# A change to a kernel

A Trainium2 kernel in raw Bass. Each change is traced through the code before it is run; then its result is given, and at the end why.

## The inputs

From the reference program:

~~~python
kernel_name = 'mk_seq_preln_d1_jaxref_r8_ea6a46'
_drawn_inputs = setup_inputs
def setup_inputs(seed: int=0):
    np.random.seed(seed)
    _w = jnp.asarray
    def _L0_attn_setup():
        import jax, jax.numpy as jnp
        import numpy as np
        NQ, NKV, HD, SW = (32, 8, 64, 64)
        QM = NQ // NKV
        def _rope_tables(L):
            inv_freq = (1.0 / 1024.0) ** jnp.linspace(0.0, 1.0, HD // 4)
            inv_freq = jnp.concatenate([inv_freq, jnp.zeros(HD // 4)])
            theta = jnp.arange(L, dtype=jnp.float32)[:, None] * inv_freq[None, :]
            return (jnp.cos(theta), jnp.sin(theta))
        def _apply_rope(x, cos, sin):
            x1, x2 = jnp.split(x, 2, axis=-1)
            return jnp.concatenate([x1 * cos + x2 * sin, -x1 * sin + x2 * cos], axis=-1)
        key = jax.random.key(seed)
        k1, k2, k3 = jax.random.split(key, 3)
        B, L, D = (1, 256, 256)
        x = jax.random.normal(k1, (B, L, D), jnp.float32)
        W_qkv = jax.random.normal(k2, (D, (NQ + 2 * NKV) * HD), jnp.float32) * 0.02
        W_out = jax.random.normal(k3, (NQ * HD, D), jnp.float32) * 0.02
        s = jnp.zeros((1, NKV, QM), jnp.float32)
        return {'x': x, 'W_qkv': W_qkv, 'W_out': W_out, 's': s}
    _L0_attn_in = _L0_attn_setup()
    def _L0_ffn_setup():
        import math
        import jax, jax.numpy as jnp
        import numpy as np
        NUM_EXPERTS = 8
        TOP_K = 2
        CAP_FACTOR = 1.25
        D_MODEL = 256
        D_HIDDEN = 1024
        B, S = (4, 256)
        key = jax.random.key(seed)
        ks = jax.random.split(key, 6)
        x = jax.random.normal(ks[0], (B, S, D_MODEL), dtype=jnp.float32)
        gating_w = jax.random.normal(ks[1], (D_MODEL, NUM_EXPERTS), dtype=jnp.float32) * (1.0 / math.sqrt(D_MODEL))
        w1 = jax.random.normal(ks[2], (NUM_EXPERTS, D_MODEL, D_HIDDEN), dtype=jnp.float32) * (1.0 / math.sqrt(D_MODEL))
        b1 = jnp.zeros((NUM_EXPERTS, D_HIDDEN), dtype=jnp.float32)
        w2 = jax.random.normal(ks[3], (NUM_EXPERTS, D_HIDDEN, D_MODEL), dtype=jnp.float32) * (1.0 / math.sqrt(D_HIDDEN))
        b2 = jnp.zeros((NUM_EXPERTS, D_MODEL), dtype=jnp.float32)
        return {'x': x, 'gating_w': gating_w, 'w1': w1, 'b1': b1, 'w2': w2, 'b2': b2}
    _L0_ffn_in = _L0_ffn_setup()
    _d = {'L0_attn_x': _L0_attn_in['x'], 'L0_attn_W_qkv': _L0_attn_in['W_qkv'], 'L0_attn_W_out': _L0_attn_in['W_out'], 'L0_attn_s': _L0_attn_in['s'], 'L0_ffn_gating_w': _L0_ffn_in['gating_w'], 'L0_ffn_w1': _L0_ffn_in['w1'], 'L0_ffn_b1': _L0_ffn_in['b1'], 'L0_ffn_w2': _L0_ffn_in['w2'], 'L0_ffn_b2': _L0_ffn_in['b2']}
    _x0 = _d['L0_attn_x']
    _d['L0_attn_x'] = jax.random.normal(jax.random.fold_in(jax.random.key(seed), 1), (4, 512, 256), dtype=_x0.dtype)
    del _x0
    return _d
def setup_inputs(seed=0):
    import zlib
    import numpy as np
    out = dict(_drawn_inputs(seed))
    spreads = {'L0_attn_s': (0.0, 0.1), 'L0_ffn_b1': (0.0, 0.1), 'L0_ffn_b2': (0.0, 0.1)}
    factors = {}
    for name, (base, spread) in spreads.items():
        noise = np.random.default_rng([zlib.crc32(name.encode()), seed]).standard_normal(out[name].shape)
        drawn = base * np.exp(spread * noise) if base else spread * noise
        out[name] = jnp.asarray(drawn.astype(out[name].dtype))
    for name, factor in factors.items():
        out[name] = (out[name] * factor).astype(out[name].dtype)
    return out
~~~

## The kernel

This version passes the check below. Parts that the changes do not touch are left out, as marked.

~~~python
from contextlib import ExitStack
import concourse.bass as bass
from concourse import mybir
from concourse.alu_op_type import AluOpType as ALU
F32 = mybir.dt.float32
F32R = mybir.dt.float32r
U32 = mybir.dt.uint32
ACT = mybir.ActivationFunctionType
AX = mybir.AxisListType.X
P = 128
B, L, D = 4, 512, 256
T = B * L
TILES = T // P
TPB = L // P
KC = D // P
NKV, QM, HD = 8, 4, 64
NQ = NKV * QM
GROUPS = B * NKV
BAND = 64
GW = QM * HD + 2 * HD
RH = HD // 4
PAIRS = QM // 2
UNITS = QM * TPB
E, HID, CAP, TOPK = 8, 1024, 640, 2
HC = HID // P
SLOTT = CAP // P
HALF = CAP // 2
EPS = 1e-5
SCALE = HD ** -0.5
MASKED = -3.0e38
NOWHERE = 1.0e6
LAG = 4
RING = 8
def moe_layer(nc, x, w_qkv, w_out, sink, gate_w, w1, b1, w2, b2, rope, out):
# ... lines 35 to 58 stand in the diff
        before = sb("before", [P, P])
        ones = sb("ones", [P, P])
        iota8 = sb("iota8", [P, E])
# ... lines 62 to 71 left out
        placed = sb("placed", [P, E])
# ... lines 73 to 81 left out
        s_const = sem("s_const")
        s_x_in = [sem(f"s_x_in{b}") for b in range(B)]
        s_w0_in = sem("s_w0_in")
        s_wo_in = sem("s_wo_in")
        s_sink_in = sem("s_sink_in")
        s_weights_in = sem("s_weights_in")
# ... lines 88 to 95 left out
        s_ln = sem("s_ln")
        s_sink = sem("s_sink")
        s_denom = sem("s_denom")
        s_place = sem("s_place")
# ... lines 100 to 102 left out
        s_passed = sem("s_passed")
        s_var = sem("s_var")
# ... lines 105 to 112 stand in the diff
        s_split = sem("s_split")
        s_qk_turned = sem("s_qk_turned")
# ... lines 115 to 125 left out
        s_recip_sb = sem("s_recip_sb")
        s_pv = sem("s_pv")
        s_heads = sem("s_heads")
        s_y = sem("s_y")
        s_residual = sem("s_residual")
        s_zero_rows = sem("s_zero_rows")
# ... lines 132 to 156 left out
        s_hidden_lo = sem("s_hidden_lo")
        s_expert = sem("s_expert")
        s_expert_sb = sem("s_expert_sb")
        s_expert_out = sem("s_expert_out")
        s_gathered = [sem("s_gathered0"), sem("s_gathered1")]
# ... lines 162 to 174 stand in the diff
        sink_cur = sb("sink_cur", [P, 2, QM], c=actx)
        sink_neg = sb("sink_neg", [P, 2, QM], c=actx)
        qk_sb = [sb(f"qk_sb{i}", [P, GW - HD], c=actx) for i in range(2)]
        v_next = sb("v_next", [P, TPB, HD], c=actx)
        rot_a = sb("rot_a", [P, (QM + 1) * 2 * RH], c=actx)
        rot_b = sb("rot_b", [P, (QM + 1) * 2 * RH], c=actx)
        qk_split = [sb(f"qk_split{i}", [P, 6 * P], F32R, c=actx) for i in range(2)]
# ... lines 182 to 188 stand in the diff
        sink_arg = sb("sink_arg", [P, UNITS], c=actx)
        sink_exp = sb("sink_exp", [P, UNITS], c=actx)
# ... lines 191 to 198 stand in the diff
        w2_raw = sb("w2_raw", [P, HC, D], c=mctx)
        b1_rows = sb("b1_rows", [E * HC, P], c=mctx)
        b1_sb = sb("b1_sb", [P, E, HC], c=mctx)
# ... lines 202 to 222 left out
        def start_ahead(eng, name):
            for s in AHEAD[name]:
                eng.sem_inc(s, 1)
        def later(n):
            return not isinstance(n, int) or n > 0
        def plain(eng):
# ... lines 229 to 242 stand in the diff
                    step(n, g, j, int(nxt), b)
                if prev:
# ... lines 245 to 250 left out
        def all_periods(eng, step, route):
# ... lines 252 to 261 left out
            with eng.Fori(0, NKV // 2 - 2) as i:
                for k in range(2):
                    period(step, i * 2 + (GROUPS - NKV + 2 + k), k)
            period(step, GROUPS - 2, 0)
            period(step, GROUPS - 1, 1, nxt=False)
# ... lines 267 to 304 stand in the diff
            sp.wait_ge(s_residual, 2 * GROUPS + 1)
            sp.dma_start(b1_rows[:, :], b1.rearrange("e (c p) -> (e c) p", p=P)).then_inc(s_bias_in, 16)
# ... lines 307 to 309 left out
            sp.wait_ge(s_scattered, 16 * TILES * TOPK)
            def slots_in(e):
                sp.dma_start(slots[:, :, :], slot_rows[bass.ds(e * CAP, CAP), :]
                             .rearrange("(p j) d -> p j d", j=SLOTT)).then_inc(s_slots_in, 16)
# ... lines 314 to 339 left out
        def _(pool):
            start_ahead(pool, "pool")
            steps = [0]
            def own(ins):
                steps[0] += 1
                ins.then_inc(s_pool, 1)
                pool.wait_ge(s_pool, steps[0])
            own(nc.gpsimd.memset(identity[:, :], 0.0))
            nc.gpsimd.affine_select(out=identity[:, :], in_=identity[:, :], compare_op=ALU.not_equal, fill=1.0,
# ... lines 349 to 364 stand in the diff
                q = g * TPB + t
                pool.wait_ge(s_proj_out, q + 1)
                if later(q - 1):
                    pool.wait_ge(s_qk_turned, q - 1)
                src, dst = qk_sb[t % 2], qk_split[t % 2]
# ... lines 370 to 376 left out
                base = before_group + q * ROT_STEPS
# ... lines 378 to 402 left out
            def group(g, j, routed=None):
                for t in range(TPB):
                    split(g, t)
                    if routed is not None:
                        scatter(routed, t)
                keep_v(g, j)
            def scatter(b, t):
# ... lines 410 to 412 left out
                for k in range(TOPK):
                    c = t * TOPK + k
                    nc.gpsimd.indirect_dma_start(
                        slot_rows, bass.IndirectOffsetOnAxis(ap=scatter_idx[:, c:c + 1], axis=0),
                        xn2[:, t, :], None, bounds_check=E * CAP - 1, oob_is_err=False).then_inc(s_scattered, 16)
# ... lines 418 to 423 left out
            nc.gpsimd.affine_select(out=before[:, :], in_=before[:, :], compare_op=ALU.is_gt, fill=0.0, base=0,
# ... lines 425 to 436 stand in the diff
            with pool.Fori(0, NKV // 2 - 2) as i:
# ... lines 438 to 441 left out
            with pool.Fori(0, E) as e:
                pool.wait_ge(s_w1_hi, e + 1)
                nc.gpsimd.tensor_tensor(w1_lo[:, :, :], w1_raw[:, :, :], w1_hi[:, :, :].bitcast(F32),
                                        ALU.subtract).then_inc(s_w1_lo, 1)
                pool.wait_ge(s_w2_hi, e + 1)
                nc.gpsimd.tensor_tensor(w2_lo[:, :, :], w2_raw[:, :, :], w2_hi[:, :, :].bitcast(F32),
                                        ALU.subtract).then_inc(s_w2_lo, 1)
            pool.wait_ge(s_expert_out, 16 * E)
            for b in range(B):
                if later(b - 1):
                    pool.wait_ge(s_combined, b - 1)
                for c in range(TPB * TOPK):
                    n = b * TPB * TOPK + c
                    nc.gpsimd.indirect_dma_start(
                        gathered[b % 2][:, c, :], None, expert_rows,
# ... lines 457 to 471 stand in the diff
                if later(q - 1):
                    act.wait_ge(s_split, q - 1)
                if t == 0 and later(g):
                    act.wait_ge(s_v, g)
                nc.scalar.activation(qk_sb[t % 2][:, :], PROJ[:, 0:GW - HD], ACT.Copy)
                nc.scalar.activation(v_next[:, t, :], PROJ[:, GW - HD:GW], ACT.Copy).then_inc(s_proj_out, 1)
            def k_out(g, j, t):
                act.wait_ge(s_qk_turned, g * TPB + t + 1)
                nc.scalar.activation(k_st[j][:, :, t * P:(t + 1) * P],
                                     KTURN[:, 0:2 * P].rearrange("p (s q) -> p s q", s=2),
                                     ACT.Copy).then_inc(s_k_ready, 1)
            def act_step(n, g, j, follow, routed):
# ... lines 484 to 486 left out
                    k_out(g, j, QK_AT[n])
# ... lines 488 to 496 stand in the diff
                                         bias=neg_max[j][:, n:n + 1], scale=-1.0,
                                         accum_out=sums[j][:, n:n + 1]).then_inc(s_probs, 1)
                u = n - LAG
                if 0 <= u < UNITS and u % 2 == 1:
# ... lines 501 to 504 left out
                    nc.scalar.activation(probs_t[h][:, :, t * P:(t + 1) * P],
                                         TURN[1][:, :].rearrange("p (c q) -> p c q", c=TPB),
                                         ACT.Copy).then_inc(s_probs_t[1], 1)
                if n in SINK_AT:
                    p = SINK_AT[n]
# ... lines 510 to 531 stand in the diff
                    nc.scalar.activation(x2T[:, half * 4:half * 4 + 4, :],
                                         KTURN[:, :].rearrange("p (c q) -> p c q", c=4),
                                         ACT.Copy).then_inc(s_x2T, 1)
# ... lines 535 to 563 left out
            def relus(e, with_w2):
                act.wait_ge(s_b1, e + 2)
                for c in range(HC):
# ... lines 567 to 570 left out
                    for half in range(2):
                        ins = nc.scalar.activation(hidden[c % 2][:, half * HALF:(half + 1) * HALF],
# ... lines 573 to 584 left out
                relus(e, True)
# ... lines 586 to 620 stand in the diff
                                      QTURN[:, :].rearrange("p (h q) -> p h q", h=QM)).then_inc(s_q_ready, 1)
            def sinks(g, j):
                cols = sink_all[:, bass.ds((g % NKV) * QM, QM)]
                nc.vector.tensor_copy(sink_cur[:, j, :], cols).then_inc(s_sink, 1)
                nc.vector.tensor_scalar(sink_neg[:, j, :], cols, -1.0, None, ALU.mult).then_inc(s_sink, 1)
            def dve_step(n, g, j, follow, routed):
                if n == -1:
                    sinks(g, j)
                if 0 <= n < UNITS:
# ... lines 630 to 634 left out
                    if later(U - RING + 1):
# ... lines 636 to 642 stand in the diff
                    h, t = divmod(u, TPB)
# ... lines 644 to 657 left out
                if n in RECIP_AT:
# ... lines 659 to 664 left out
                    nc.vector.reciprocal(recip[:, 8 * p:8 * p + 8], denom[:, 8 * p:8 * p + 8]).then_inc(s_denom, 1)
# ... lines 666 to 668 left out
                    nc.vector.tensor_copy(recip_cols[:, :, :, :],
                                          recip[:, 8 * p:8 * p + 8].rearrange("p (h t) -> p t h", t=TPB)
                                          .unsqueeze(3).broadcast_to([P, TPB, 2, HD])).then_inc(s_recip, 1)
                if n in HEADS_AT:
                    p = HEADS_AT[n]
                    dve.wait_ge(s_pv, 2 * g + p + 1 + 1)
# ... lines 675 to 681 stand in the diff
                    if later(2 * g):
                        dve.wait_ge(s_residual, 2 * g + 1)
                    rows = x_sb[:, bass.ds((g // NKV) * TPB + 2 * half, 2), :]
                    nc.vector.tensor_tensor(rows, rows, PROJ[:, :].rearrange("p (t d) -> p t d", t=2),
# ... lines 686 to 708 stand in the diff
                    plain(dve)
                    ln(nc.vector.bn_stats(stats[:, t, :], x_sb[:, bass.ds(b * TPB + t, 1), :]
                                          .rearrange("p a d -> p (a d)")), 2 * t + 1)
# ... lines 712 to 727 stand in the diff
                        nc.vector.tensor_scalar(xn2[:, t, :],
                                                x_sb[:, bass.ds(b * TPB + t, 1), :].rearrange("p a d -> p (a d)"),
                                                mean_var[:, t, 0:1], rstd[:, t:t + 1],
                                                ALU.subtract, ALU.mult).then_inc(s_norm2, 1)
# ... lines 732 to 830 left out
            for b in range(B):
# ... lines 832 to 835 left out
                for t in range(TPB):
                    n = b * TPB + t
                    nc.vector.scalar_tensor_tensor(combined[i][:, t, :], gathered[i][:, 2 * t, :],
                                                   item_w[:, 2 * n:2 * n + 1], x_sb[:, n, :],
                                                   ALU.mult, ALU.add).then_inc(s_first, 1)
                dve.wait_ge(s_first, TPB * (b + 1))
                for t in range(TPB):
                    n = b * TPB + t
                    ins = nc.vector.scalar_tensor_tensor(combined[i][:, t, :], gathered[i][:, 2 * t + 1, :],
                                                         item_w[:, 2 * n + 1:2 * n + 2], combined[i][:, t, :],
                                                         ALU.mult, ALU.add)
                ins.then_inc(s_combined, 1)
        @block.tensor
# ... lines 849 to 870 stand in the diff
                    pe.wait_ge(s_proj_out, q)
# ... lines 872 to 880 stand in the diff
                pe.wait_ge(s_split, q + 1)
                if later(q):
                    pe.wait_ge(s_q_ready, q)
                    pe.wait_ge(s_k_ready, q)
                if t == 0 and later(2 * g - 2):
                    pe.wait_ge(s_recip_sb, 2 * g - 2)
                if t == 3 and later(2 * g - 1):
                    pe.wait_ge(s_recip_sb, 2 * g - 1)
                if t == 0 and routed is not None:
                    pe.wait_ge(s_x2T, routed * 2 + 2)
                src = qk_split[t % 2]
# ... lines 892 to 894 left out
                for s in range(2):
                    ins = nc.tensor.transpose(KTURN[:, s * P:(s + 1) * P].bitcast(F32R),
                                              src[:, (QM + s) * P:(QM + s + 1) * P], identity_r[:, :])
                ins.then_inc(s_qk_turned, 1)
            def pe_step(n, g, j, follow, routed):
# ... lines 900 to 934 left out
                if n in PV_AT:
# ... lines 936 to 944 left out
                    for hh in range(2):
                        ins = nc.tensor.matmul(OUT[hh * HD:(hh + 1) * HD, :], v_sb[j][:, c, :],
# ... lines 947 to 949 left out
                if n in Y_AT:
# ... lines 951 to 956 left out
                    for tt in range(2):
                        t = 2 * half + tt
                        for p in range(PAIRS):
                            ins = nc.tensor.matmul(
                                PROJ[:, tt * D:(tt + 1) * D], heads[p][:, t * P:(t + 1) * P],
                                wo_sb[:, bass.ds((g % NKV) * PAIRS + p, 1), :].rearrange("p a n -> p (a n)"),
                                start=(p == 0), stop=(p == PAIRS - 1))
# ... lines 964 to 983 stand in the diff
            def pe_route(r, b, last):
                if r in (3, 4):
# ... lines 986 to 989 left out
                    elif not last:
                        pe.wait_ge(s_k_ready, b * (NKV * TPB) + (NKV + 2) * TPB)
                    for m in range(2 * KC):
                        t, kc = 2 * half + m // KC, m % KC
                        ins = nc.tensor.transpose(KTURN[:, m * P:(m + 1) * P], xn2[:, t, kc * P:(kc + 1) * P],
                                                  identity[:, :])
                    ins.then_inc(s_norm2_turned, 1)
                if r == 6:
# ... lines 998 to 1000 left out
                    for t in range(TPB):
                        for kc in range(KC):
                            ins = nc.tensor.matmul(PROJ[:, t * E:(t + 1) * E], x2T[:, t * KC + kc, :],
# ... lines 1004 to 1023 left out
            def turn_slots(e):
# ... lines 1025 to 1028 left out
                for m in range(KC * SLOTT):
                    kc, s = divmod(m, SLOTT)
                    ins = nc.tensor.transpose(banks[m // 4][:, (m % 4) * P:(m % 4 + 1) * P],
                                              slots[:, s, kc * P:(kc + 1) * P], identity[:, :])
                    if m % 4 == 3 or m == KC * SLOTT - 1:
                        ins.then_inc(s_slots_turned, 1)
            W1X = [(w1_hi, slots_hi), (w1_hi, slots_lo), (w1_lo, slots_hi)]
            W2X = [(hidden_hi, w2_hi), (hidden_hi, w2_lo), (hidden_lo, w2_hi)]
            def to_hidden(e):
                pe.wait_ge(s_slots_lo, e * 3 + 3)
                pe.wait_ge(s_w1_lo, e + 1)
# ... lines 1040 to 1046 stand in the diff
                        for kc in range(KC):
                            for m, (w, a) in enumerate(W1X):
                                at = kc * CAP + half * HALF
                                ins = nc.tensor.matmul(banks[4 + 2 * (c % 2) + half][:, 0:HALF],
                                                       w[:, kc, c * P:(c + 1) * P], a[:, at:at + HALF],
                                                       start=(kc == 0 and m == 0), stop=(kc == KC - 1 and m == 2))
# ... lines 1053 to 1063 stand in the diff
                    ins.then_inc(s_expert, 1)
            turn_slots(0)
# ... lines 1066 to 1099 left out
~~~

## The check

Each version is built for the chip and then run in the instruction-level simulator with its race detector on. The run must end, and the outputs must be finite and agree with the reference within bounds. A version can fail by a data race, a semaphore race, a deadlock, NaN or inf, wrong values, a read of memory that it has not written, or a refusal by the build. The simulator fills memory that was never written with NaN and refuses most reads of bytes that still belong to an earlier tile.

## Change 1, to the kernel above

~~~diff
--- before.py
+++ after.py
@@ -35,24 +35,26 @@
     ctx = ExitStack()
     with ctx:
         slot_rows = nc.dram_tensor("slot_rows", (E * CAP, D), F32, kind="Internal").ap()
+        x_parts = nc.dram_tensor("x_parts", (B, P, 2 * KC * L), F32, kind="Internal").ap()
         expert_rows = nc.dram_tensor("expert_rows", (E * CAP, D), F32, kind="Internal").ap()
         def sem(name):
             return ctx.enter_context(nc.semaphore(name))
         def sb(name, shape, dt=F32, c=ctx):
             return c.enter_context(nc.sbuf_tensor(name, shape, dt))
         banks = [ctx.enter_context(nc.psum_tensor(f"bank{i}", [P, 512], F32)) for i in range(8)]
-        FFN2 = banks[4:8] + banks[3:4]
+        FFN2 = banks[3:8]
         SCORE, TURN = banks[0:2], banks[2:4]
         OUT, PROJ, QTURN, KTURN = banks[4], banks[5], banks[6], banks[7]
+        LN_TILES = TILES - TPB
         x_sb = sb("x_sb", [P, TILES, D])
         identity = sb("identity", [P, P])
-        stats = sb("stats", [P, TPB, 6])
-        mean_var = sb("mean_var", [P, TPB, 2])
-        var_eps = sb("var_eps", [P, TPB])
-        std = sb("std", [P, TPB])
-        rstd0 = sb("rstd0", [P, TPB])
-        newton = sb("newton", [P, TPB])
-        rstd = sb("rstd", [P, TPB])
+        stats = sb("stats", [P, LN_TILES, 6])
+        mean_var = sb("mean_var", [P, LN_TILES, 2])
+        var_eps = sb("var_eps", [P, LN_TILES])
+        std = sb("std", [P, LN_TILES])
+        rstd0 = sb("rstd0", [P, LN_TILES])
+        newton = sb("newton", [P, LN_TILES])
+        rstd = sb("rstd", [P, LN_TILES])
         gate_sb = sb("gate_sb", [P, KC, E])
         xn2 = sb("xn2", [P, TPB, D])
         x2T = sb("x2T", [P, TPB * KC, P])
@@ -105,8 +107,13 @@
         s_std = sem("s_std")
         s_norm = sem("s_norm")
         s_norm_turned = sem("s_norm_turned")
-        s_xT = sem("s_xT")
+        s_xT_hi = sem("s_xT_hi")
+        s_xT_lo = sem("s_xT_lo")
+        s_parts_out = sem("s_parts_out")
+        s_wq_hi = sem("s_wq_hi")
+        s_wq_lo = sem("s_wq_lo")
         s_xcur = sem("s_xcur")
+        s_batch = sem("s_batch")
         s_proj = sem("s_proj")
         s_proj_out = sem("s_proj_out")
         s_v = sem("s_v")
@@ -162,13 +169,12 @@
         s_combined = sem("s_combined")
         s_out = [sem("s_out0"), sem("s_out1")]
         actx = ExitStack()
-        xT = sb("xT", [P, KC, T - L], c=actx)
-        w_sb = sb("w_sb", [P, KC, NKV, GW], c=actx)
+        w_qkv_hi = sb("w_qkv_hi", [P, KC, NKV, GW], F32R, c=actx)
+        w_qkv_lo = sb("w_qkv_lo", [P, KC, NKV, GW], F32R, c=actx)
         wo_sb = sb("wo_sb", [P, NQ // 2, D], c=actx)
-        xcur = sb("xcur", [P, KC, L], c=actx)
-        xn = sb("xn", [P, 2, D], c=actx)
-        zeros = sb("zeros", [P, D], c=actx)
-        mask = sb("mask", [P, TPB, L], c=actx)
+        xcur = sb("xcur", [P, 2, KC, L], F32R, c=actx)
+        MASK_W = 2 * L - P
+        mask = sb("mask", [P, MASK_W], c=actx)
         rope_sb = sb("rope_sb", [P, TPB, 3, RH], c=actx)
         identity_r = sb("identity_r", [P, P], F32R, c=actx)
         sink_all = sb("sink_all", [P, NQ], c=actx)
@@ -182,7 +188,8 @@
         q_st = [sb(f"q_st{i}", [P, QM, L], F32R, c=actx) for i in range(2)]
         k_st = [sb(f"k_st{i}", [P, 2, L], F32R, c=actx) for i in range(2)]
         v_sb = [sb(f"v_sb{i}", [P, TPB, HD], c=actx) for i in range(2)]
-        probs = [sb(f"probs{i}", [P, L], c=actx) for i in range(RING)]
+        probs_ring = sb("probs_ring", [P, RING, L], c=actx)
+        probs = [probs_ring[:, i, :] for i in range(RING)]
         probs_t = [sb(f"probs_t{h}", [P, TPB, L], c=actx) for h in range(QM)]
         neg_max = [sb(f"neg_max{i}", [P, UNITS], c=actx) for i in range(2)]
         sums = [sb(f"sums{i}", [P, UNITS], c=actx) for i in range(2)]
@@ -191,8 +198,9 @@
         denom = sb("denom", [P, UNITS], c=actx)
         recip = sb("recip", [P, UNITS], c=actx)
         recip_cols = sb("recip_cols", [P, TPB, 2, HD], c=actx)
-        recip_sb = [sb(f"recip_sb{p}", [P, L], c=actx) for p in range(PAIRS)]
-        heads = [sb(f"heads{p}", [P, L], c=actx) for p in range(PAIRS)]
+        recip_sb = sb("recip_sb", [P, L], c=actx)
+        heads_sb = sb("heads_sb", [P, PAIRS, L], c=actx)
+        heads = [heads_sb[:, p, :] for p in range(PAIRS)]
         actx.close()
         mctx = ExitStack()
         w1_raw = sb("w1_raw", [P, KC, HID], c=mctx)
@@ -229,14 +237,14 @@
             eng.sem_inc(s_passed, 1)
         x_rows = x.rearrange("b (t p) d -> p (b t) d", p=P)
         out_rows = out.rearrange("b (t p) d -> p (b t) d", p=P)
-        PROJ_AT = {-15: 0, -13: 1, -12: 2, -7: 3}
+        PROJ_AT = {-15: 0, -13: 1, -11: 2, -7: 3}
         QK_AT = {-11: 0, -8: 1, -5: 2, -2: 3}
-        PV_AT = {13 + 8 * p + c: (p, c) for p in range(PAIRS) for c in range(TPB)}
+        PV_AT = {13 + 9 * p + c: (p, c) for p in range(PAIRS) for c in range(TPB)}
         SINK_AT = {8: 0, 16: 1}
         RECIP_AT = {10: 0, 17: 1}
         WIDEN_AT = {13: 0, 19: 1}
-        HEADS_AT = {17: 0, 25: 1}
-        Y_AT = {26: 0, 28: 1}
+        HEADS_AT = {17: 0, 26: 1}
+        Y_AT = {27: 0, 29: 1}
         def period(step, g, j, prev=True, cur=True, nxt=True, also=None, b=None):
             for n in range(UNITS):
                 if cur:
@@ -267,38 +275,54 @@
             period(step, GROUPS, 0, cur=False, nxt=False, also=route_first(B - 1))
             for r in range(UNITS):
                 route(r, B - 1, True)
+        def xT_part(n, part):
+            b, t = divmod(n, TPB)
+            if b == 0:
+                return xcur[:, part, :, t * P:(t + 1) * P]
+            return probs_t[b][:, part * KC:(part + 1) * KC, t * P:(t + 1) * P].bitcast(F32R)
+        NORM_BANKS = banks[0:4]
+        WQ_RAW = [(first, buf.rearrange("p h q -> p (h q)")[:, 0:KC * n * GW]
+                   .rearrange("p (c s n) -> p c s n", c=KC, n=GW), n)
+                  for first, buf, n in [(0, heads_sb[:, :, :], 1), (1, probs_ring[:, :, :], 5), (6, probs_t[0][:, :, :], 2)]]
+        def wq_raw(a, b):
+            for first, view, n in WQ_RAW:
+                if first <= a and b <= first + n:
+                    return view[:, :, a - first:b - first, :]
         block = ctx.enter_context(nc.Block())
         @block.sync
         def _(sp):
             sp.dma_start(x_sb[:, 0:TPB, :], x_rows[:, 0:TPB, :]).then_inc(s_x_in[0], 16)
             QW, KW = NQ * HD, NKV * HD
             parts = [(0, QM * HD, 0), (QM * HD, HD, QW), (QM * HD + HD, HD, QW + KW)]
-            for at, width, col in parts:
-                sp.dma_start(w_sb[:, :, 0, at:at + width],
-                             w_qkv[:, col:col + width].rearrange("(c p) n -> p c n", p=P)).then_inc(s_w0_in, 16)
+            def load_wq(first, n, done):
+                for kc in range(KC):
+                    rows = w_qkv[kc * P:(kc + 1) * P, :]
+                    for at, width, col in parts:
+                        a = col + first * width
+                        sp.dma_start(wq_raw(first, first + n)[:, kc, :, at:at + width],
+                                     rows[:, a:a + n * width].rearrange("p (g n) -> p g n", n=width)).then_inc(done, 16)
+            load_wq(0, 1, s_w0_in)
             sp.dma_start(rope_sb[:, :, :, :], rope).then_inc(s_small_in, 16)
-            sp.wait_ge(s_w0_in, 16 * 3)
+            sp.wait_ge(s_w0_in, 16 * 3 * KC)
             for b in range(1, B):
                 sp.dma_start(x_sb[:, b * TPB:(b + 1) * TPB, :],
                              x_rows[:, b * TPB:(b + 1) * TPB, :]).then_inc(s_x_in[b], 16)
-            for kc in range(KC):
-                rows = w_qkv[kc * P:(kc + 1) * P, :]
-                for at, width, col in parts:
-                    sp.dma_start(w_sb[:, kc, 1:NKV, at:at + width],
-                                 rows[:, col + width:col + NKV * width].rearrange("p (g n) -> p g n", n=width)
-                                 ).then_inc(s_weights_in, 16)
+            load_wq(1, 5, s_weights_in)
+            load_wq(6, 2, s_weights_in)
             sp.dma_start(sink_all[:, :], sink.rearrange("a k m -> a (k m)").partition_broadcast(P)
                          .rearrange("p a n -> p (a n)")).then_inc(s_sink_in, 16)
             sp.dma_start(wo_sb[:, :, :], w_out.rearrange("(c p) n -> p c n", p=P)).then_inc(s_wo_in, 16)
             sp.dma_start(gate_sb[:, :, :], gate_w.rearrange("(c p) e -> p c e", p=P)).then_inc(s_gate_in, 16)
             sp.wait_ge(s_const, 3)
             sp.dma_start(slot_rows.rearrange("(p j) d -> p j d", p=P),
-                         zeros[:, :].unsqueeze(1).broadcast_to([P, E * CAP // P, D])).then_inc(s_zero_rows, 16)
-            sp.wait_ge(s_xT, TILES)
-            with sp.Fori(1, B) as b:
-                sp.wait_ge(s_proj, b * (NKV * TPB))
-                sp.dma_start(xcur[:, :, :], xT[:, :, bass.ds(b * L - L, L)]).then_inc(s_xcur, 16)
-            sp.wait_ge(s_xcur, 16 * (B - 1))
+                         x2T[:, 0:KC, :].rearrange("p c d -> p (c d)").unsqueeze(1)
+                         .broadcast_to([P, E * CAP // P, D])).then_inc(s_zero_rows, 16)
+            sp.wait_ge(s_xT_lo, TPB)
+            sp.sem_inc(s_batch, 1)
+            for b in range(1, B):
+                sp.wait_ge(s_xT_hi, (b + 1) * TPB)
+                sp.wait_ge(s_xT_lo, (b + 1) * TPB)
+                sp.dma_start(x_parts[b], probs_t[b][:, :, :].rearrange("p c q -> p (c q)")).then_inc(s_parts_out, 16)
             sp.wait_ge(s_proj, GROUPS * TPB)
             sp.dma_start(w1_raw[:, :, :], w1[0].rearrange("(c p) n -> p c n", p=P)).then_inc(s_w1_in, 16)
             sp.dma_start(w2_raw[:, :, :], w2[0].rearrange("(c p) n -> p c n", p=P)).then_inc(s_w2_in, 16)
@@ -349,16 +373,13 @@
                                     base=0, pattern=[[-1, P]], channel_multiplier=1).then_inc(s_const, 1)
             pool.wait_ge(s_const, 1)
             nc.gpsimd.tensor_copy(identity_r[:, :], identity[:, :]).then_inc(s_const, 1)
-            nc.gpsimd.memset(zeros[:, :], 0.0)
-            own(nc.gpsimd.memset(mask[:, :, :], MASKED))
-            for t in range(TPB):
-                own(nc.gpsimd.affine_select(out=mask[:, t, :], in_=mask[:, t, :], compare_op=ALU.is_ge, fill=0.0,
-                                            base=t * P, pattern=[[-1, L]], channel_multiplier=1))
-                last = nc.gpsimd.affine_select(out=mask[:, t, :], in_=mask[:, t, :], compare_op=ALU.is_ge, fill=0.0,
-                                               base=BAND - 1 - t * P, pattern=[[1, L]], channel_multiplier=-1)
-                if t < TPB - 1:
-                    own(last)
-            last.then_inc(s_const, 1)
+            nc.gpsimd.memset(x2T[:, 0:KC, :], 0.0)
+            own(nc.gpsimd.memset(mask[:, :], MASKED))
+            own(nc.gpsimd.affine_select(out=mask[:, :], in_=mask[:, :], compare_op=ALU.is_ge, fill=0.0,
+                                        base=L - P, pattern=[[-1, MASK_W]], channel_multiplier=1))
+            nc.gpsimd.affine_select(out=mask[:, :], in_=mask[:, :], compare_op=ALU.is_ge, fill=0.0,
+                                    base=BAND - 1 - (L - P), pattern=[[1, MASK_W]],
+                                    channel_multiplier=-1).then_inc(s_const, 1)
             before_group = steps[0]
             ROT_STEPS = 4
             def split(g, t):
@@ -425,12 +446,20 @@
                                     pattern=[[1, P]], channel_multiplier=-1).then_inc(s_const, 1)
             for g in range(1, 4):
                 group(g, g % 2)
+            pool.wait_ge(s_parts_out, 16 * (B - 1))
             pool.wait_ge(s_zero_rows, 16)
             with pool.Fori(0, B - 1) as b:
-                with pool.Fori(0, NKV // 2 - 1) as i:
+                with pool.Fori(0, NKV // 2 - 2) as i:
                     for j in range(2):
                         group(b * NKV + i * 2 + (j + 4), j)
-                group(b * NKV + (NKV + 2), 0)
+                pool.wait_ge(s_proj, b * (NKV * TPB) + NKV * TPB)
+                plain(pool)
+                nc.gpsimd.dma_start(xcur[:, :, :, :].rearrange("p a c q -> p (a c q)"),
+                                    x_parts[bass.ds(b + 1, 1)].rearrange("a p n -> p (a n)")).then_inc(s_xcur, 16)
+                pool.wait_ge(s_xcur, b * 16 + 16)
+                pool.sem_inc(s_batch, 1)
+                for j in range(3):
+                    group(b * NKV + (NKV + j), j % 2)
                 group(b * NKV + (NKV + 3), 1, routed=b)
                 pool.wait_ge(s_scattered, b * (16 * TPB * TOPK) + 16 * TPB * TOPK)
                 pool.sem_inc(s_rows_gone, 1)
@@ -457,15 +486,16 @@
                         bass.IndirectOffsetOnAxis(ap=gather_idx[:, n:n + 1], axis=0)).then_inc(s_gathered[b % 2], 16)
         @block.scalar
         def _(act):
-            def norm_out(b):
-                act.wait_ge(s_var, b + 1)
-                nc.scalar.activation(std[:, :], var_eps[:, :], ACT.Sqrt).then_inc(s_std, 1)
-                for t in range(TPB):
-                    act.wait_ge(s_norm_turned, b * TPB + t + 1)
-                    rows = xcur[:, :, t * P:(t + 1) * P] if b == 0 else xT[:, :, (b - 1) * L + t * P:(b - 1) * L + (t + 1) * P]
-                    nc.scalar.activation(rows,
-                                         SCORE[t % 2][:, 0:D].rearrange("p (c q) -> p c q", c=KC),
-                                         ACT.Copy).then_inc(s_xT, 1)
+            def root(n):
+                act.wait_ge(s_var, n + 1)
+                nc.scalar.activation(std[:, 0:(TPB, LN_TILES)[n]], var_eps[:, 0:(TPB, LN_TILES)[n]],
+                                     ACT.Sqrt).then_inc(s_std, 1)
+            def norm_hi(n):
+                act.wait_ge(s_norm_turned, n + 1)
+                nc.scalar.activation(xT_part(n, 0), NORM_BANKS[n % 4][:, 0:D].rearrange("p (c q) -> p c q", c=KC),
+                                     ACT.Copy).then_inc(s_xT_hi, 1)
+            def wq_hi(a, b):
+                nc.scalar.activation(w_qkv_hi[:, :, a:b, :], wq_raw(a, b), ACT.Copy).then_inc(s_wq_hi, 1)
             def proj_out(g, t):
                 q = g * TPB + t
                 act.wait_ge(s_proj, q + 1)
@@ -488,9 +518,9 @@
                 if n - 1 in WIDEN_AT:
                     p = WIDEN_AT[n - 1]
                     act.wait_ge(s_recip_wide, 2 * g + p + 1)
-                    if later(2 * g + p - 1):
-                        act.wait_ge(s_heads, 2 * g + p - 1 + 1)
-                    nc.scalar.activation(recip_sb[p][:, :], QTURN[:, :], ACT.Copy).then_inc(s_recip_sb, 1)
+                    if later(2 * g + p):
+                        act.wait_ge(s_heads, 2 * g + p + 1)
+                    nc.scalar.activation(recip_sb[:, :], QTURN[:, :], ACT.Copy).then_inc(s_recip_sb, 1)
                 if 0 <= n < UNITS:
                     act.wait_ge(s_neg_max, g * UNITS + n + 1)
                     nc.scalar.activation(probs[n % RING][:, :], probs[n % RING][:, :], ACT.Exp,
@@ -510,22 +540,37 @@
                     act.wait_ge(s_sink_arg, 2 * g + p + 1)
                     nc.scalar.activation(sink_exp[:, 8 * p:8 * p + 8], sink_arg[:, 8 * p:8 * p + 8],
                                          ACT.Exp).then_inc(s_sink_exp, 1)
-            norm_out(0)
-            proj_out(0, 0)
-            proj_out(0, 1)
-            norm_out(1)
+            act.wait_ge(s_w0_in, 16 * 3 * KC)
+            wq_hi(0, 1)
+            root(0)
+            for n in range(TPB):
+                norm_hi(n)
+            for t in range(2):
+                proj_out(0, t)
+            act.wait_ge(s_weights_in, 16 * 6 * KC)
+            wq_hi(1, 2)
+            root(1)
+            wq_hi(2, 6)
             proj_out(0, 2)
+            for n in range(TPB, 2 * TPB):
+                norm_hi(n)
             k_out(0, 0, 0)
-            norm_out(2)
+            for n in range(2 * TPB, 3 * TPB):
+                norm_hi(n)
             proj_out(0, 3)
             k_out(0, 0, 1)
-            norm_out(3)
+            for n in range(3 * TPB, 4 * TPB):
+                norm_hi(n)
+            wq_hi(6, 8)
             k_out(0, 0, 2)
             k_out(0, 0, 3)
+            act.wait_ge(s_parts_out, 16 * (B - 1))
             def act_route(r, b, last):
                 if r == 0:
-                    act.wait_ge(s_var, b + (B + 1))
-                    nc.scalar.activation(std[:, :], var_eps[:, :], ACT.Sqrt).then_inc(s_std, 1)
+                    act.wait_ge(s_var, b + 3)
+                    nc.scalar.activation(std[:, 0:TPB], var_eps[:, 0:TPB], ACT.Sqrt).then_inc(s_std, 1)
+                if r == 3:
+                    act.wait_ge(s_zero_rows, 16)
                 if r in (3, 4):
                     half = r - 3
                     act.wait_ge(s_norm2_turned, b * 2 + half + 1)
@@ -586,35 +631,41 @@
         @block.vector
         def _(dve):
             start_ahead(dve, "dve")
-            def layernorm_stats(src, n):
-                k = n * 13
-                for t in range(TPB):
-                    nc.vector.bn_stats(stats[:, t, :], src(t)).then_inc(s_ln, 1)
-                    dve.wait_ge(s_ln, k + 2 * t + 1)
-                    plain(dve)
+            LN_STEPS = [0, 2 * TPB + 5, 2 * TPB + 5 + 2 * LN_TILES + 5]
+            def layernorm(n, first, tiles):
+                k = LN_STEPS[n] + 2 * tiles
+                for t in range(tiles):
+                    if t % TPB == 0:
+                        dve.wait_ge(s_x_in[(first + t) // TPB], 16)
+                    nc.vector.bn_stats(stats[:, t, :], x_sb[:, first + t, :]).then_inc(s_ln, 1)
+                    dve.wait_ge(s_ln, LN_STEPS[n] + 2 * t + 1)
                     nc.vector.bn_aggr(mean_var[:, t, :], stats[:, t, :]).then_inc(s_ln, 1)
-                dve.wait_ge(s_ln, k + 8)
-                nc.vector.tensor_scalar(var_eps[:, :], mean_var[:, :, 1], EPS, None, ALU.add).then_inc(s_var, 1)
+                dve.wait_ge(s_ln, k)
+                nc.vector.tensor_scalar(var_eps[:, 0:tiles], mean_var[:, 0:tiles, 1], EPS, None, ALU.add).then_inc(s_var, 1)
                 dve.wait_ge(s_std, n + 1)
-                nc.vector.reciprocal(rstd0[:, :], std[:, :]).then_inc(s_ln, 1)
-                dve.wait_ge(s_ln, k + 9)
-                nc.vector.tensor_tensor(newton[:, :], rstd0[:, :], rstd0[:, :], ALU.mult).then_inc(s_ln, 1)
-                dve.wait_ge(s_ln, k + 10)
-                nc.vector.tensor_tensor(newton[:, :], newton[:, :], var_eps[:, :], ALU.mult).then_inc(s_ln, 1)
-                dve.wait_ge(s_ln, k + 11)
-                nc.vector.tensor_scalar(newton[:, :], newton[:, :], -0.5, 1.5, ALU.mult, ALU.add).then_inc(s_ln, 1)
-                dve.wait_ge(s_ln, k + 12)
-                nc.vector.tensor_tensor(rstd[:, :], rstd0[:, :], newton[:, :], ALU.mult).then_inc(s_ln, 1)
-                dve.wait_ge(s_ln, k + 13)
-            nc.vector.memset(placed[:, :], 0.0).then_inc(s_place, 1)
-            def norm(b):
-                dve.wait_ge(s_x_in[b], 16)
-                layernorm_stats(lambda t: x_sb[:, b * TPB + t, :], b)
-                for t in range(TPB):
-                    if later(b * TPB + t - 1):
-                        dve.wait_ge(s_norm_turned, b * TPB + t - 1)
-                    nc.vector.tensor_scalar(xn[:, t % 2, :], x_sb[:, b * TPB + t, :], mean_var[:, t, 0:1],
-                                            rstd[:, t:t + 1], ALU.subtract, ALU.mult).then_inc(s_norm, 1)
+                nc.vector.reciprocal(rstd0[:, 0:tiles], std[:, 0:tiles]).then_inc(s_ln, 1)
+                dve.wait_ge(s_ln, k + 1)
+                nc.vector.tensor_tensor(newton[:, 0:tiles], rstd0[:, 0:tiles], rstd0[:, 0:tiles], ALU.mult).then_inc(s_ln, 1)
+                dve.wait_ge(s_ln, k + 2)
+                nc.vector.tensor_tensor(newton[:, 0:tiles], newton[:, 0:tiles], var_eps[:, 0:tiles], ALU.mult).then_inc(s_ln, 1)
+                dve.wait_ge(s_ln, k + 3)
+                nc.vector.tensor_scalar(newton[:, 0:tiles], newton[:, 0:tiles], -0.5, 1.5, ALU.mult, ALU.add).then_inc(s_ln, 1)
+                dve.wait_ge(s_ln, k + 4)
+                nc.vector.tensor_tensor(rstd[:, 0:tiles], rstd0[:, 0:tiles], newton[:, 0:tiles], ALU.mult).then_inc(s_ln, 1)
+                dve.wait_ge(s_ln, k + 5)
+            def normalise(n, t):
+                if n >= TPB:
+                    dve.wait_ge(s_norm_turned, n - TPB + 1)
+                nc.vector.tensor_scalar(xn2[:, n % TPB, :], x_sb[:, n, :], mean_var[:, t, 0:1],
+                                        rstd[:, t:t + 1], ALU.subtract, ALU.mult).then_inc(s_norm, 1)
+            def norm_lo(n):
+                dve.wait_ge(s_xT_hi, n + 1)
+                nc.vector.tensor_tensor(xT_part(n, 1), NORM_BANKS[n % 4][:, 0:D].rearrange("p (c q) -> p c q", c=KC),
+                                        xT_part(n, 0).bitcast(F32), ALU.subtract).then_inc(s_xT_lo, 1)
+            def wq_lo(a, b, n):
+                dve.wait_ge(s_wq_hi, n)
+                nc.vector.tensor_tensor(w_qkv_lo[:, :, a:b, :], wq_raw(a, b), w_qkv_hi[:, :, a:b, :].bitcast(F32),
+                                        ALU.subtract).then_inc(s_wq_lo, 1)
             def q_out(g, j, t):
                 dve.wait_ge(s_qk_turned, g * TPB + t + 1)
                 nc.vector.tensor_copy(q_st[j][:, :, t * P:(t + 1) * P],
@@ -636,7 +687,7 @@
                         dve.wait_ge(s_turned, U - RING + 1)
                     plain(dve)
                     nc.vector.tensor_tensor_reduce(
-                        probs[n % RING][:, :], SCORE[n % 2][:, :], mask[:, t, :], -SCALE, sink_neg[:, j, h:h + 1],
+                        probs[n % RING][:, :], SCORE[n % 2][:, :], mask[:, L - P - t * P:2 * L - P - t * P], -SCALE, sink_neg[:, j, h:h + 1],
                         ALU.add, ALU.min, neg_max[j][:, n:n + 1]).then_inc(s_neg_max, 1)
                 u = n - LAG
                 if 0 <= u < UNITS and u % 2 == 0:
@@ -675,7 +726,7 @@
                     dve.wait_ge(s_recip_sb, 2 * g + p + 1)
                     if later(2 * g):
                         dve.wait_ge(s_y, 2 * g + 1)
-                    nc.vector.tensor_tensor(heads[p][:, :], OUT[:, :], recip_sb[p][:, :], ALU.mult).then_inc(s_heads, 1)
+                    nc.vector.tensor_tensor(heads[p][:, :], OUT[:, :], recip_sb[:, :], ALU.mult).then_inc(s_heads, 1)
                 if n - 1 in Y_AT:
                     half = Y_AT[n - 1]
                     dve.wait_ge(s_y, 2 * g + half + 1 + 1)
@@ -686,23 +737,35 @@
                                             ALU.add).then_inc(s_residual, 1)
                 if n in QK_AT:
                     q_out(g, j, QK_AT[n])
-            norm(0)
-            norm(1)
-            q_out(0, 0, 0)
-            norm(2)
-            q_out(0, 0, 1)
-            norm(3)
-            q_out(0, 0, 2)
+            nc.vector.memset(placed[:, :], 0.0).then_inc(s_place, 1)
+            layernorm(0, 0, TPB)
+            for n in range(TPB):
+                normalise(n, n)
+            wq_lo(0, 1, 1)
+            for n in range(TPB):
+                norm_lo(n)
+            layernorm(1, TPB, LN_TILES)
+            for b in range(1, B):
+                for n in range(b * TPB, b * TPB + TPB):
+                    normalise(n, n - TPB)
+                if b == 1:
+                    wq_lo(1, 2, 2)
+                for n in range(b * TPB, b * TPB + TPB):
+                    norm_lo(n)
+                q_out(0, 0, b - 1)
+            wq_lo(2, 6, 3)
             q_out(0, 0, 3)
             dve.wait_ge(s_sink_in, 16)
             sinks(0, 0)
+            wq_lo(6, 8, 4)
+            dve.wait_ge(s_parts_out, 16 * (B - 1))
             def dve_route(r, b, last):
                 def step(ins, n):
                     ins.then_inc(s_route, 1)
                     dve.wait_ge(s_route, b * 12 + n)
                 def ln(ins, n):
                     ins.then_inc(s_ln, 1)
-                    dve.wait_ge(s_ln, (b + B) * 13 + n)
+                    dve.wait_ge(s_ln, b * 13 + (LN_STEPS[2] + n))
                 if r < 0:
                     t = r - ROUTE_FROM
                     dve.wait_ge(s_residual, b * (2 * NKV) + (2 * NKV + t // 2))
@@ -712,16 +775,16 @@
                     plain(dve)
                     nc.vector.bn_aggr(mean_var[:, t, :], stats[:, t, :]).then_inc(s_ln, 1)
                 if r == 0:
-                    dve.wait_ge(s_ln, (b + B) * 13 + 8)
-                    nc.vector.tensor_scalar(var_eps[:, :], mean_var[:, :, 1], EPS, None, ALU.add).then_inc(s_var, 1)
+                    dve.wait_ge(s_ln, b * 13 + (LN_STEPS[2] + 8))
+                    nc.vector.tensor_scalar(var_eps[:, 0:TPB], mean_var[:, 0:TPB, 1], EPS, None, ALU.add).then_inc(s_var, 1)
                 if r == 1:
-                    dve.wait_ge(s_std, b + (B + 1))
-                    ln(nc.vector.reciprocal(rstd0[:, :], std[:, :]), 9)
-                    ln(nc.vector.tensor_tensor(newton[:, :], rstd0[:, :], rstd0[:, :], ALU.mult), 10)
-                    ln(nc.vector.tensor_tensor(newton[:, :], newton[:, :], var_eps[:, :], ALU.mult), 11)
+                    dve.wait_ge(s_std, b + 3)
+                    ln(nc.vector.reciprocal(rstd0[:, 0:TPB], std[:, 0:TPB]), 9)
+                    ln(nc.vector.tensor_tensor(newton[:, 0:TPB], rstd0[:, 0:TPB], rstd0[:, 0:TPB], ALU.mult), 10)
+                    ln(nc.vector.tensor_tensor(newton[:, 0:TPB], newton[:, 0:TPB], var_eps[:, 0:TPB], ALU.mult), 11)
                 if r == 2:
-                    ln(nc.vector.tensor_scalar(newton[:, :], newton[:, :], -0.5, 1.5, ALU.mult, ALU.add), 12)
-                    ln(nc.vector.tensor_tensor(rstd[:, :], rstd0[:, :], newton[:, :], ALU.mult), 13)
+                    ln(nc.vector.tensor_scalar(newton[:, 0:TPB], newton[:, 0:TPB], -0.5, 1.5, ALU.mult, ALU.add), 12)
+                    ln(nc.vector.tensor_tensor(rstd[:, 0:TPB], rstd0[:, 0:TPB], newton[:, 0:TPB], ALU.mult), 13)
                     dve.wait_ge(s_rows_gone, b + 1)
                 if r in (2, 3):
                     for t in (2 * r - 4, 2 * r - 3):
@@ -849,22 +912,18 @@
         def _(pe):
             start_ahead(pe, "pe")
             pe.wait_ge(s_const, 2)
-            def turn_norm(b):
-                for t in range(TPB):
-                    n = b * TPB + t
-                    pe.wait_ge(s_norm, n + 1)
-                    if n >= 2:
-                        pe.wait_ge(s_xT, n - 1)
-                    for kc in range(KC):
-                        ins = nc.tensor.transpose(SCORE[t % 2][:, kc * P:(kc + 1) * P],
-                                                  xn[:, t % 2, kc * P:(kc + 1) * P], identity[:, :])
-                    ins.then_inc(s_norm_turned, 1)
+            def turn_norm(n):
+                pe.wait_ge(s_norm, n + 1)
+                if n >= 4:
+                    pe.wait_ge(s_xT_lo, n - 3)
+                for kc in range(KC):
+                    ins = nc.tensor.transpose(NORM_BANKS[n % 4][:, kc * P:(kc + 1) * P],
+                                              xn2[:, n % TPB, kc * P:(kc + 1) * P], identity[:, :])
+                ins.then_inc(s_norm_turned, 1)
             def project(g, t, routed=None):
                 q = g * TPB + t
                 if t == 0:
-                    pe.wait_ge(s_xT, TPB)
-                    if later(g - 1):
-                        pe.wait_ge(s_xcur, (g // NKV) * 16)
+                    pe.wait_ge(s_batch, (g // NKV) + 1)
                     if later(2 * g - 4):
                         pe.wait_ge(s_residual, 2 * g - 4 + 1)
                 if later(q):
@@ -872,9 +931,10 @@
                 if t == 3 and routed is not None:
                     pe.wait_ge(s_shifted, routed + 1)
                 for kc in range(KC):
-                    ins = nc.tensor.matmul(PROJ[:, 0:GW], xcur[:, kc, t * P:(t + 1) * P],
-                                           w_sb[:, kc, bass.ds(g % NKV, 1), :].rearrange("p a n -> p (a n)"),
-                                           start=(kc == 0), stop=(kc == KC - 1))
+                    for m, (part, w) in enumerate([(0, w_qkv_hi), (0, w_qkv_lo), (1, w_qkv_hi)]):
+                        ins = nc.tensor.matmul(PROJ[:, 0:GW], xcur[:, part, kc, t * P:(t + 1) * P],
+                                               w[:, kc, bass.ds(g % NKV, 1), :].rearrange("p a n -> p (a n)"),
+                                               start=(kc == 0 and m == 0), stop=(kc == KC - 1 and m == 2))
                 ins.then_inc(s_proj, 1)
             def turn_qk(g, t, routed=None):
                 q = g * TPB + t
@@ -964,20 +1024,24 @@
                     ins.then_inc(s_y, 1)
                 if n in QK_AT:
                     turn_qk(g, QK_AT[n], routed)
-            turn_norm(0)
-            pe.wait_ge(s_w0_in, 16 * 3)
-            project(0, 0)
-            project(0, 1)
-            turn_norm(1)
+            for n in range(TPB):
+                turn_norm(n)
+            pe.wait_ge(s_wq_lo, 1)
+            for t in range(2):
+                project(0, t)
             project(0, 2)
+            for n in range(TPB, 2 * TPB):
+                turn_norm(n)
             turn_qk(0, 0)
-            turn_norm(2)
+            for n in range(2 * TPB, 3 * TPB):
+                turn_norm(n)
             project(0, 3)
             turn_qk(0, 1)
-            turn_norm(3)
+            for n in range(3 * TPB, 4 * TPB):
+                turn_norm(n)
             turn_qk(0, 2)
             turn_qk(0, 3)
-            pe.wait_ge(s_weights_in, 16 * 3 * KC)
+            pe.wait_ge(s_wq_lo, 4)
             pe.wait_ge(s_wo_in, 16)
             pe.wait_ge(s_gate_in, 16)
             pe.wait_ge(s_const, 4)
@@ -1040,7 +1104,7 @@
                 for c in range(HC):
                     n = e * HC + c
                     if c < 2 and later(e):
-                        pe.wait_ge(s_expert_sb, e * SLOTT - (3 if c == 0 else 1))
+                        pe.wait_ge(s_expert_sb, e * SLOTT - (2 if c == 0 else 0))
                     if later(n - 1):
                         pe.wait_ge(s_relu, n - 1)
                     for half in range(2):
@@ -1053,11 +1117,10 @@
                     ins.then_inc(s_hidden, 1)
             def to_rows(e):
                 pe.wait_ge(s_w2_lo, e + 1)
-                pe.wait_ge(s_hidden_lo, e * HC + HC)
-                if later(e):
-                    pe.wait_ge(s_expert_sb, e * SLOTT)
                 for s in range(SLOTT):
                     for c in range(HC):
+                        if s == 0:
+                            pe.wait_ge(s_hidden_lo, e * HC + (c + 1))
                         for m, (a, w) in enumerate(W2X):
                             ins = nc.tensor.matmul(FFN2[s][:, 0:D], a[:, c, s * P:(s + 1) * P], w[:, c, :],
                                                    start=(c == 0 and m == 0), stop=(c == HC - 1 and m == 2))
~~~

### Trace

1. The hunks in order.
- Allocations: `x_parts` in DRAM; `FFN2 = banks[3:8]`; the LayerNorm statistics widen to `LN_TILES` = 12.
- Semaphores: `s_xT` splits into hi/lo; `s_parts_out`, `s_wq_hi`, `s_wq_lo`, `s_batch` are new.
- Attention buffers: `w_sb`, `xT`, `xn`, `zeros` go; `w_qkv_hi/lo`, a two-part F32R `xcur` and a 896-wide `mask` come.
- `probs` and `heads` become views; `recip_sb` becomes single.
- Schedule: `PROJ_AT`, `PV_AT`, `HEADS_AT`, `Y_AT` move.
- SP: raw weights are staged in `heads_sb`, `probs_ring`, `probs_t[0]`; parts are stored to DRAM.
- Pool: mask build, `x2T` zeros, the `xcur` reload.
- ACT, DVE, PE: new prologue, step counts, three-term projection.
- MoE: `s_expert_sb` and `s_hidden_lo` waits.

2. Staging shapes. GW = 384. `heads_sb` holds 1024 floats and needs 768; `probs_ring` 4096 and needs 3840; `probs_t[0]` 2048 and needs 1536. `wq_raw` for (0,1), (1,2), (2,6), (6,8), (1,6) finds a view each time. `load_wq` issues 6 DMAs per call: `s_w0_in` reaches 96 = `16 * 3 * KC`; `s_weights_in` gets two calls, 192 = `16 * 6 * KC`. Both waits ask for the full total, the only value that the Trainium skill's DMA page accepts as landed.

3. Mask. Is the slice the old tile? With x = L-P-tP+q, the first select tests (L-P)+p-x = tP+p-q, and the second BAND-1-tP+q-p, both the old expressions. Slices run 384:896 at t=0 and 0:512 at t=3, in bounds. `s_const` still gets its third increment from the last select.

4. Zeros. `memset(x2T[:, 0:KC, :])` carries no increment; SP waits `s_const` 3, set by a later Pool instruction that completes on all cores, each core working in order. The next writer of `x2T` is `act_route` at r = 3, 4, behind the new `act.wait_ge(s_zero_rows, 16)`. 2×128 = D columns.

5. LayerNorm counts. `LN_STEPS` = 0, 13, 42. `layernorm(0,0,4)`: bn steps end at 8, Newton at 13. `layernorm(1,4,12)`: k = 13+24 = 37, ends at 42. Route b starts at 42+13b and ends 13 later. `s_var`/`s_std` stand at 2 after the prologue, and the route waits b+3. `plain(dve)` is gone before `bn_aggr`; each call bumped `s_passed`, of which no wait is printed, and `bn_stats` already stood straight after a constant wait. Overwriting `mean_var` and `rstd` in the second call follows `norm_lo` 0–3, whose `s_xT_hi` waits cover `normalise` 0–3 through PE and ACT, and `var_eps` follows the `s_std` wait.

6. Prologue as a deadlock hunt.
- DVE `layernorm(0)` needs `root(0)`, which follows `wq_hi(0,1)` on ACT. PE turns 0–3 into banks 0–3, ACT copies hi, DVE subtracts lo. SP sees `s_xT_lo` 4 and raises `s_batch` to 1.
- `project(0,0)` needs `s_wq_lo` 1, issued before `norm_lo(0)`. `proj_out(0,0)`, `(0,1)` run, then `root(1)` frees `layernorm(1)`.
- `project(0,2)` needs `s_proj_out` 2; `proj_out(0,2)` needs `s_split` 1 from Pool.
- `turn_norm(4)` needs `s_norm` 5 and `s_xT_lo` 1. `normalise(4)` needs `s_norm_turned` 1, met.
- Middle: `q_out(0,0,0)` and `k_out(0,0,0)` need `turn_qk(0,0)`, placed before `turn_norm(8)`. `turn_norm(8)` needs `s_xT_lo` 5, and `norm_lo(4)` precedes that `q_out`.
- Last: `turn_qk(0,3)` needs `s_k_ready` 3; ACT gives it after `norm_hi(15)` and `wq_hi(6,8)`. DVE reaches `wq_lo(6,8,4)` before its `s_parts_out` wait, so PE's `s_wq_lo` 4 is met. `s_wq_hi` counts 1 to 4 agree. No cycle.

7. Banks 0–3. ACT reads bank n%4, then DVE after `s_xT_hi` n+1, then PE refills after `s_xT_lo` n-3. No two engines share a bank. Scores begin after `pe.wait_ge(s_wq_lo, 4)`, later in DVE's order than every `norm_lo`.

8. Borrowed buffers. Could `probs_t[1..3]` be overwritten before their DMA? ACT and DVE, the writers, both wait `s_parts_out` 48, three DMAs each behind hi and lo counts of (b+1)*4. `probs_t[0]` and the ring are last read by `wq_lo`; DVE has waited for each `wq_hi`, and it writes the ring only after waiting for scores that PE issues behind its `s_wq_lo` 4. ACT's `probs_t` writes follow transposes behind PE's `s_wq_lo` 4.

9. Reload of `xcur`. Source F32, destination F32R is a cast; the skill's DMA page allows that only from GpSimd, and `nc.gpsimd.dma_start` issues it. The store from SP is F32 to F32. Flat order is (part, kc, q), 2048 columns on both sides. `"a p n -> p (a n)"` merges a dim of size 1, a harmless form unless the builder is strict about strides. Pool waits `s_parts_out` 48, then `s_proj` 32(b+1), so all readers of the old batch are done; `s_xcur` 16(b+1) precedes `s_batch`.

10. Group count. Per b: 2×2 groups b*8+4..7, three at 8, 9, 10, then 11 routed; parities 0,1,0,1. PE's `project(8,0)` needs `s_batch` 2. Pool's wait needs projections up to group 7, already issued by PE. Do two engines incrementing `s_batch` race? SP's increment leads PE to `s_proj`, which leads Pool, so they are ordered.

11. Single `recip_sb`. Copy k=2g+p now waits `s_heads` k+1; the old k for two buffers implies one increment ahead, so all k earlier heads are done. p=1 copies at n=20 after heads at 17; the next p=0 at 14 (previous 30) after heads at 26. Heads 26 follows PV 22–25, and Y at 27 follows heads.

12. Moved Y. Residuals now fall at n=28 and 30, slots 12 and 14. Route statistics cover four tiles with r<0, so `ROUTE_FROM` must be -4: slots 12–15, tile 0 in slot 12 and tile 2 in slot 14. DVE waits `s_residual` for its own instruction, so the residual must be issued earlier within the slot. `if prev:` is printed; the place of `also` is left out. If `also` comes last, this holds. Project t=2 at -11 shares a step with `turn_qk(0)`: its needs, `s_proj_out` 2 and `s_split`, come from earlier steps, so either order works.

13. Projection. Six F32R matmuls, start on the first, stop on the last, 384 columns in one bank; only lo×lo is dropped. Every operand is written as F32R by ACT, DVE or the casting DMA.

14. MoE. Evacuation order is banks 3,4,5,6,7. c=0 uses 4, 5: three done, `e*5-2`. c=1 uses 6, 7: `e*5`, which also frees bank 3 for `to_rows`. At s=0 each chunk waits `s_hidden_lo` c+1, so s=1 in bank 4 starts after all eight. `turn_slots` uses banks 0–2.

15. Space. Attention buffers come to about 174,300 bytes and the printed common ones 26,800: 201,100 of about 212,800, leaving about 11 KiB for unprinted routing tiles, most of them likely small. `w1_raw` and `w2_raw` alias the first 16 KiB, inside `w_qkv_hi`, dead at SP's `s_proj` wait.

16. Weighing. No fault stands. The remaining doubts are the slot order of `also`, the unprinted space and the size-1 merge. The riskiest access is the `xcur` reload, closed by `pool.wait_ge(s_proj, b * (NKV * TPB) + NKV * TPB)` and the `s_xcur` wait before `s_batch`. The forecast is a pass.

Verdict before the run: it passes the check (chance of passing: 79 in 100).

### Result

The version passed the check.

## Why change 1 passed

A near version deadlocked:

~~~text
DeadlockException: Deadlock detected!
simulate(): machine quiescent with 16 timeline(s) still parked — deadlock:
  Core 0: DVE waits for an instruction of its own.
  The program has branches, so an instruction said to be still to come may never run.
  Core 0: DVE is stuck at I-4455 (TensorTensor, kernel.py:835): s_place (Sem120) is 0 and must be >= 1. DVE I-4459 (TensorTensor, kernel.py:837) would add 1, but comes 2 instructions after this wait, on the same engine; 1 more instruction would add to it.
[cut]
~~~

From that version to this one:

~~~diff
--- before.py
+++ after.py
@@ -738,4 +738,5 @@
                 if n in QK_AT:
                     q_out(g, j, QK_AT[n])
+            nc.vector.memset(placed[:, :], 0.0).then_inc(s_place, 1)
             layernorm(0, 0, TPB)
             for n in range(TPB):
~~~

The line that the near version lacks is one that moves when the LayerNorm code is rewritten. The DVE hunk deletes `layernorm_stats` and `norm`, and between them stood `nc.vector.memset(placed[:, :], 0.0).then_inc(s_place, 1)`. The change puts the same line back just before `layernorm(0, 0, TPB)`, so `s_place` still reaches 1 and `placed` is still zeroed.

The near version differs only in lacking that line. Its message says that DVE is stuck at a TensorTensor because `s_place` "is 0 and must be >= 1", and that the next increment it names, I-4459, "comes 2 instructions after this wait, on the same engine". DVE issues in order, so an increment behind the blocked wait can never arrive. The message counts 16 timelines still parked; the part shown names DVE alone.

The deciding rule comes from the message and the code: a wait needs an increment that can run before it, and here the memset supplies the first one. The waiting lines themselves are left out. Had only the increment survived without the memset, `placed` would start as unwritten memory (not run). On the chip the same missing increment would leave DVE waiting as well (not run).

The trace in hindsight. The forecast was right, but no step examined the line that the near version lacks. Step 1 does not list the moved memset of `placed`, and step 6 tests the prologue for cycles without `s_place`. The forecast rests mostly on steps 5 to 10, which close the LayerNorm counts, the prologue order, the borrowed buffers and the `xcur` reload.



Steps 11, 12, 14 and 15 lean on left-out lines: the `AHEAD` counts, `ROUTE_FROM` and the place of `also`, the evacuation order, and the unprinted buffers. The pass settles for the build and simulator the slot order of `also`, the space and the size-1 merge.

To carry over. When a block of helper functions is replaced, list every plain statement that stood between them, and check that each initialising write and its semaphore increment reappears on that engine ahead of the first wait that needs it.
